# A change to a kernel

A Trainium2 kernel in raw Bass. Each change is traced through the code before it is run; then its result is given, and at the end why.

## The inputs

From the reference program:

~~~python
kernel_name = 'mk_macaron_d1_jaxref_r8_23a6ed'
~~~

The reference program's inputs, by name, type and shape:

~~~text
L0_attn_x: float32 [8, 1024, 128]
L0_attn_ln_scale: float32 [128]
L0_attn_ln_bias: float32 [128]
L0_attn_W_hidden: float32 [128, 512]
L0_attn_b_hidden: float32 [512]
L0_attn_W_qk: float32 [128, 128]
L0_attn_b_qk: float32 [128]
L0_attn_os_weight: float32 [2, 128]
L0_attn_os_bias: float32 [2, 128]
L0_attn_W_out: float32 [256, 128]
L0_attn_b_out: float32 [128]
L0_ffn_gate_w: float32 [8, 128]
L0_ffn_gate_b: float32 [8]
L0_ffn_w1: float32 [8, 128, 176]
L0_ffn_b1: float32 [8, 176]
L0_ffn_w3: float32 [8, 128, 176]
L0_ffn_b3: float32 [8, 176]
L0_ffn_w2: float32 [8, 176, 128]
L0_ffn_b2: float32 [8, 128]
L0_ffn_sw1: float32 [128, 176]
L0_ffn_sb1: float32 [176]
L0_ffn_sw3: float32 [128, 176]
L0_ffn_sb3: float32 [176]
L0_ffn_sw2: float32 [176, 128]
L0_ffn_sb2: float32 [128]
~~~

## The kernel

This version passes the check below. Parts that the changes do not touch are left out, as marked.

~~~python
from contextlib import ExitStack
import numpy as np
import concourse.bass as bass
from concourse import mybir
F32 = mybir.dt.float32
F32R = mybir.dt.float32r
I32 = mybir.dt.int32
ALU = mybir.AluOpType
ACT = mybir.ActivationFunctionType
AX = mybir.AxisListType
B, N, D = 8, 1024, 128
E, H, HID = 8, 176, 256
P = 128
KT = N // P
HALF = N // 2
# ... lines 16 to 18 left out
W_UL, W_A, W_B, EW = UP, 2 * UP, 2 * UP + D, 2 * UP + 3 * D
# ... lines 20 to 22 left out
BROWS = H - P
WS = 2 * HID + D + 2 * D
O_QK, O_OUT = 2 * HID, 2 * HID + D
C_LNS, C_LNB, C_BQK, C_BG, C_QW, C_KW, C_QB, C_KB, C_HB, C_GB = 0, 1, 2, 3, 5, 6, 7, 8, 9, 10
# ... lines 27 to 42 stand in the diff
        self.first_tile = first_tile
        self.first_of_next = f * B + batches[-1] + 1
def make_groups():
    out, k = [], 0
    for f in range(2):
        tile = 0
        for batches in GROUPS[f]:
            out.append(Group(k, f, batches, tile))
            tile += out[-1].n_tiles
            k += 1
# ... lines 53 to 61 stand in the diff
         act_b=14, order=14, rank=15, down=15, select=16, residual=16, prefix=17, place=18,
# ... lines 63 to 69 stand in the diff
           qk=-6, silu_qk=-5, make_q0=-4, v0=-4, make_k0=-3, silu_v0=-3, make_k1=-1, v1=-1, silu_v1=0, make_q1=1,
# ... lines 71 to 75 left out
EXP_START = 50
WEIGHTS = dict(last_a=0, high_a=1, low_a=3, last_e=6, high_e=8, high_down=10, low_e=12, high_s=14, low_s=22)
# ... lines 78 to 84 stand in the diff
            slots.append([])
        slots[k].append(stage)
    def prep(k, i):
# ... lines 88 to 91 left out
        if i % B == g.batches[-1]:
            for s in range(2):
                at(k + steps["place"] + TABLE[i // B] + s, "table", g, s)
    def comb(k, i):
# ... lines 96 to 101 stand in the diff
    for name, k in WEIGHTS.items():
        at(k, "weights", name)
# ... lines 104 to 106 left out
    first, second = [g for g in GS if g.f == 0]
    for n, b in enumerate(first.batches):
        comb(EXP_START + first.n_tiles + EXP_LAG + 1 + 9 * n, b)
    base = EXP_START + len(TILES[0]) + 8
# ... lines 111 to 119 left out
    for b in range(B):
        prep(base + b * ATT_PERIOD + PREP_START, B + b)
# ... lines 122 to 134 stand in the diff
                weights(*a)
            elif stage == "prep":
                prep(*a)
            elif stage == "table":
                table(*a)
            elif stage == "exp":
# ... lines 141 to 146 stand in the diff
                score(*a)
            elif stage in ("value", "value_first") and value:
                value(*a)
EARLY = ("times_g0", "times_g1", "residual0", "residual1", "residual", "times_a", "shift", "place")
LATE = ("times_b",)
def vector_order(stage):
    if stage[0] == "exp":
        return 0
# ... lines 155 to 161 stand in the diff
    def __init__(self, tensor, full, free):
        self.t, self.full, self.free, self.fills, self.uses = tensor, full, free, 0, 0
# ... lines 164 to 167 left out
        self.t, self.full, self.free, self.filled, self.freed = bank.t, bank.full, bank.free, bank.fills, bank.uses
class Tick:
    def __init__(self, sem):
        self.sem, self.n = sem, 0
    def up(self):
        self.n += 1
        return self.sem, 1
COMB = {}
for slot in SLOTS:
# ... lines 177 to 183 stand in the diff
            words = 1
            for s in shape[1:]:
                words *= s
            t = nc.alloc_sbuf_tensor_at(name, shape, dt, offset=top[0])
            top[0] += -(-words * 4 // 64) * 64
            return t
        def sem(name):
            return ctx.enter_context(nc.semaphore(name))
        def ps(name, shape):
            return ctx.enter_context(nc.psum_tensor(name, shape, F32))
        rp = [Bank(ps(f"rp{k}", [P, N])[:, 0:N], sem(f"rp_full{k}"), sem(f"rp_free{k}")) for k in range(2)]
        accs = ps("accs", [P, N])
        acc = [Bank(accs[:, k * HALF:(k + 1) * HALF], sem(f"acc_full{k}"), sem(f"acc_free{k}")) for k in range(2)]
# ... lines 197 to 204 stand in the diff
        top[0] = here
# ... lines 206 to 213 left out
        const = sb("const", [P, NCONST])
        tri, ones = sb("tri", [P, P], F32R), sb("ones", [P, P], F32R)
        zero = sb("zero", [P, ST])
        ident, margin = const[:, K_ID:K_ID + P], const[:, K_MARGIN:K_MARGIN + E * E]
        erow = const[:, K_E:K_E + E]
        st = [sb(f"st{k}", [P, KT, 6]) for k in range(2)]
        mv = [sb(f"mv{k}", [P, KT, 2]) for k in range(4)]
# ... lines 221 to 228 stand in the diff
        mx, sm, rc = sb("mx", [P, KT]), sb("sm", [P, KT]), sb("rc", [P, KT])
        mp = sb("mp", [P, 2, KT * E])
        sel = sb("sel", [P, KT * E], F32R)
        upto = sb("upto", [P, KT * E], F32R)
# ... lines 233 to 239 stand in the diff
        ev, lv = sb("ev", [1, NTMAX]), sb("lv", [1, NTMAX])
        tab = [sb(f"tab{g.k}", [1, 2 * NTMAX + E], I32) for g in GS]
# ... lines 242 to 245 left out
        ms = sb("ms", [P, 2, GMAX * KT * E])
# ... lines 247 to 253 stand in the diff
        here = top[0]
        es_h = [sb(f"es_h{k}", [P, ST], F32R) for k in range(2)]
        es_l = [sb(f"es_l{k}", [P, ST], F32R) for k in range(2)]
        yo = [sb(f"yo{k}", [P, 2, D]) for k in range(4)]
        after = top[0]
        top[0] = here
        ua = [sb(f"ua{k}", [P, N]) for k in range(2)]
        assert top[0] >= after
        over = top[0]
# ... lines 263 to 269 left out
        (axf, ax_l), (kf, k_l), (qf, q_l) = (split(k, N) for k in ("ax_l", "k_l", "q_l"))
        vf = sb("vf", [P, KT * HID])
# ... lines 272 to 277 stand in the diff
        wsf, bvf = sb("wsf", [P, WS]), sb("bvf", [1, HID])
        warm = sb("warm", [P, 1])
        assert max(top[0], end) <= nc.sbuf_usable_end, (top[0], end, nc.sbuf_usable_end)
        x_loaded = [sem(f"x_loaded{b}") for b in range(B)]
        consts_loaded, cols_loaded, wa_loaded, we_loaded, w2_loaded, ws_loaded = (
            sem(k) for k in ("consts_loaded", "cols_loaded", "wa_loaded", "we_loaded", "w2_loaded", "ws_loaded"))
        bv_loaded = sem("bv_loaded")
        spare_done, zero_done, scattered = sem("spare_done"), sem("zero_done"), [sem(f"scattered{k}") for k in range(3)]
# ... lines 286 to 291 stand in the diff
            sem(k) for k in ("wa_ready", "we_ready", "w2_ready", "ws_ready", "bv_ready"))
        norm, route, xsum, tabs = Tick(sem("norm")), Tick(sem("route")), Tick(sem("xsum")), Tick(sem("tabs"))
        xn_done, xna_done, xh_done, lg_done, sl_done = (sem(k) for k in ("xn_done", "xna_done", "xh_done", "lg_done", "sl_done"))
        upto_done = sem("upto_done")
        sel_done, carry_done, idx_done, tab_done, row_done = (
            sem(k) for k in ("sel_done", "carry_done", "idx_done", "tab_done", "row_done"))
# ... lines 298 to 300 left out
        comb_done, bias_done = sem("comb_done"), sem("bias_done")
        axh_done, axl_done, kqf_done, kqh_done, kql_done = (
            sem(k) for k in ("axh_done", "axl_done", "kqf_done", "kqh_done", "kql_done"))
        a_done, av_done = sem("a_done"), sem("av_done")
        use = {}
        def c(k):
            return col[:, k:k + 1]
        def half(t, h):
            return t[:, h * HALF:(h + 1) * HALF]
        def tile(t, k):
            return t[:, k * P:(k + 1) * P]
        def xtile(b, t):
            return X[:, b * N + t * P:b * N + (t + 1) * P]
        def columns(at, width):
            return wb[:, 0:E * EW].rearrange("p (e w) -> p e w", w=EW)[:, :, at:at + width]
        def pair(t, at, width):
# ... lines 317 to 322 stand in the diff
        def slot_rows(t, at):
            return t[bass.ds(at, ST), :].rearrange("(p k) d -> p (k d)", p=P)
        def x_batch(t, b):
# ... lines 326 to 331 stand in the diff
            return 256 * len([j for j in range(i) if xn_no(j) == k])
        block = ctx.enter_context(nc.Block())
        @block.tensor
        def _(pe):
# ... lines 336 to 348 left out
            def take_turn(k):
                turn_next[k] += 1
                return take(turns[k][turn_next[k] % len(turns[k])])
            def product(o, ah, al, bh, bl, start=True, stop=True):
# ... lines 353 to 361 stand in the diff
                pass
            def prep(i, name):
                b, f = i % B, i // B
                mine, big = 2 * f, (None, 1)[f]
                if name in ("turn0", "turn1"):
                    h = int(name[-1])
# ... lines 368 to 374 stand in the diff
                    for h in range(2):
                        u = use["xt", i, h]
                        pe.wait_ge(u.free, u.freed)
# ... lines 378 to 422 left out
            def exp(f, s):
                tiles = TILES[f]
                turned, up = s < len(tiles), 0 <= s - 2 < len(tiles)
                if turned or up:
# ... lines 427 to 429 left out
                    if up:
                        n = BASE[f] + s - 2
                        if s - 2 < 2:
                            pe.wait_ge(use["ex", n].free, use["ex", n].freed)
                        else:
                            pe.wait_ge(esl_done, n + 1 - 2 * (f + 1))
                        if tiles[s - 2][1] == 0:
                            pe.wait_ge(tab_done, tiles[s - 2][0].k + 1)
                            pe.wait_ge(we_ready, 1)
# ... lines 439 to 448 stand in the diff
                        use["up", n] = u
# ... lines 450 to 462 left out
                if 0 <= s - 7 < len(tiles):
# ... lines 464 to 468 left out
                    pe.wait_ge(before.free, before.freed)
                    u = use["y", n] = take_turn(f)
                    for k in range(2):
                        mm(tile(u.t, k), tile(ht[n % 2], k), wd[:, bass.ds(w + W_A, D)], start=True, stop=False)
                        last = mm(tile(u.t, k), tile(ht[n % 2], 2), wd[:, bass.ds(w + W_B + k * D, D)],
# ... lines 474 to 479 stand in the diff
                    pe.wait_ge(kql_done, 4 * b + 2 + m // 2)
# ... lines 481 to 485 left out
            def value(b, m, s):
# ... lines 487 to 504 left out
            def att(b, name):
# ... lines 506 to 536 left out
                elif name in ("project0", "project1"):
# ... lines 538 to 541 left out
                    for t in range(4):
# ... lines 543 to 549 stand in the diff
            act.wait_ge(init_done, 1)
            act_fn(warm[:], zero[:, 0:1], ACT.Silu)
            def weights(name):
# ... lines 553 to 560 left out
                elif name == "high_down":
                    act.wait_ge(w2_loaded, 16)
                    down = wd[:, 0:E * EW].rearrange("p (e w) -> p e w", w=EW)
# ... lines 564 to 614 left out
            def exp(f, s):
# ... lines 616 to 641 left out
                if 0 <= s - 4 < len(tiles):
# ... lines 643 to 650 left out
                    whole, rest = hs[n % 2][:, 0:2 * P], hs[n % 2][:, 2 * P:3 * P]
                    act_fn(two(whole), u3[n % 3][:, :, 0:P], ACT.Silu)
# ... lines 653 to 658 stand in the diff
                    u = use["ax", b, h]
# ... lines 660 to 663 left out
                    act_fn(half(axf, h), u.t, ACT.Identity, bias=c(C_LNB), scale=c(C_LNS)).then_inc(u.free, 1)
# ... lines 665 to 685 left out
            def score(b, m):
# ... lines 687 to 689 left out
                if n == 0:
                    for k in range(4):
                        act.wait_ge(stored[k], 16 * len(range(k, BASE[1], 4)))
                if n >= 2:
                    act.wait_ge(av_done, n - 1)
# ... lines 695 to 701 stand in the diff
            x_at, norm_at = {}, {}
# ... lines 703 to 718 left out
            def rstd(key, one, two, steps):
# ... lines 720 to 736 left out
                    last.then_inc(*norm.up())
# ... lines 738 to 748 stand in the diff
                if name == "last_a":
                    dve.wait_ge(wa_loaded, 32)
                    v.tensor_tensor(ra[:], ra[:], la[:], ALU.subtract).then_inc(moved, 1)
                    dve.wait_ge(consts_loaded, 16)
# ... lines 753 to 777 left out
            def wide(t):
# ... lines 779 to 784 stand in the diff
                rk = te(rank[:, at * KT * E:(at + 1) * KT * E])
# ... lines 786 to 793 left out
                elif name in ("norm0", "norm1"):
                    h = int(name[-1])
                    k = xn_no(i)
                    if h == 0:
                        if scattered_by(i, k):
# ... lines 799 to 805 stand in the diff
                    dve.wait_ge(xh_done, 2 * i + h + 1)
                    v.tensor_tensor(half(xt_l, h), u.t, half(xt_h, h).bitcast(F32), ALU.subtract).then_inc(u.free, 1)
                elif name == "shift":
# ... lines 809 to 811 left out
                    v.tensor_reduce(dn[:], both, AX.X, ALU.add).then_inc(u.free, 1)
# ... lines 813 to 856 left out
                elif name == "place":
# ... lines 858 to 861 left out
                    v.scalar_tensor_tensor(posf[:], erow.unsqueeze(1).to_broadcast([P, KT, E]), float(g.stride),
                                           te(u.t[:, 0:KT * E]), ALU.mult, ALU.add).then_inc(u.free, 1)
# ... lines 864 to 868 left out
                    else:
# ... lines 870 to 875 stand in the diff
                    dve.wait_ge(route.sem, route.n)
                    if g.k >= 2 and b == g.batches[0]:
                        for k in range(3):
                            dve.wait_ge(scattered[k], scattered_by(GS[g.k - 2].first_of_next, k))
# ... lines 880 to 887 stand in the diff
                    dve.wait_ge(route.sem, route.n)
                    v.tensor_reduce(w12[i][:], mp[:].rearrange("p j (t e) -> p (j t) e", e=E), AX.X, ALU.add)\
                        .then_inc(*route.up())
                elif name == "times_a":
                    u, third = use["first_a", i], use["third_a", i]
                    dve.wait_ge(third.free, third.freed)
# ... lines 894 to 905 left out
            def table(g, k):
# ... lines 907 to 937 left out
                v.tensor_scalar(lv[:], lv[:], float(ST), None, ALU.mult).then_inc(*tabs.up())
                dve.wait_ge(tabs.sem, tabs.n)
                v.scalar_tensor_tensor(t[:, 0:n], ev[:], float(g.stride), lv[:], ALU.mult, ALU.add)
# ... lines 941 to 946 stand in the diff
                dve.wait_ge(tabs.sem, tabs.n)
                v.scalar_tensor_tensor(sh[:], sh[:], float(ST), eo[:], ALU.mult, ALU.subtract).then_inc(*tabs.up())
# ... lines 949 to 963 left out
            def exp(f, s):
                tiles = TILES[f]
                x_tile, up = 0 <= s - 1 < len(tiles), 0 <= s - 3 < len(tiles)
                if x_tile:
# ... lines 968 to 970 left out
                    if up:
                        dve.wait_ge(u3_done, BASE[f] + s - 2)
                    last = v.tensor_tensor(two(es_l[n % 2]), pair(u.t, UP, P), two(es_h[n % 2]).bitcast(F32), ALU.subtract)
                    if up:
# ... lines 975 to 980 stand in the diff
                    dve.wait_ge(u3_done, n + 1)
                    if x_tile:
                        dve.wait_ge(esl_done, BASE[f] + s - 2 * (f + 1))
                    v.tensor_tensor(u3[n % 3][:], pair(u.t, 0, H), u3[n % 3][:], ALU.mult).then_inc(u.free, 1)
                if 0 <= s - 8 < len(tiles):
# ... lines 986 to 994 stand in the diff
                b, at = i % B, 4 * COMB[i] + s
                dve.wait_ge(gathered[at % 4], 64 * (at // 4 + 1))
                dve.wait_ge(*x_at[b])
                for j in range(2):
                    for q in range(2):
                        t = 2 * s + q
                        last = v.scalar_tensor_tensor(xtile(b, t), yg[:, at % 4, q, j, :], w12[i][:, j * KT + t:j * KT + t + 1],
                                                      xtile(b, t), ALU.mult, ALU.add)
                    if j == 0:
                        last.then_inc(*xsum.up())
# ... lines 1005 to 1010 stand in the diff
# ... lines 1011 to 1056 left out
                elif name in ("residual0", "residual1"):
# ... lines 1058 to 1061 left out
                    part = X[:, b * N + h * HALF:b * N + (h + 1) * HALF]
                    v.tensor_tensor(part, u.t, part, ALU.add).then_inc(u.free, 1)
                    x_at[b] = (u.free, u.freed)
                elif name == "add_bias":
# ... lines 1066 to 1072 stand in the diff
            gp.memset(zero[:], 0.0).then_inc(init_done, 1)
            for k in range(3):
                gp.memset(xn[k][:], 1.0)
            for k in range(2):
                rest = two(hs[k][:, 2 * P:3 * P])
                gp.memset(rest[:, :, BROWS + 1:64], 0.0)
                last = gp.memset(rest[:, :, BROWS:BROWS + 1], 1.0)
# ... lines 1080 to 1097 stand in the diff
                    return
                g = group_of(i)
                at = 4 * COMB[i] + s
                if s == 0:
                    pool.wait_ge(row_done, g.k + 1)
                    done = BASE[g.f] + g.first_tile + g.n_tiles
                    for k in range(4):
                        pool.wait_ge(stored[k], 16 * len(range(k, done, 4)))
                if at >= 4:
                    pool.wait_ge(comb_done, at - 3)
                for q in range(2):
                    for j in range(2):
                        place = bass.IndirectOffsetOnAxis(ap=row[g.k][:, g.batches.index(i % B), j, 2 * s + q:2 * s + q + 1], axis=0)
                        gp.indirect_dma_start(out=yg[:, at % 4, q, j, :], out_offset=None, in_=ys[g.k], in_offset=place)\
# ... lines 1112 to 1118 stand in the diff
                sp.dma_start(X[:, b * N:(b + 1) * N], x_batch(x, b)).then_inc(x_loaded[b], 16)
            load_x(0)
            sp.dma_start(ra[:], raw_a).then_inc(wa_loaded, 16)
            sp.dma_start(la[:], last_a).then_inc(wa_loaded, 16)
            sp.dma_start(const[:], consts).then_inc(consts_loaded, 16)
            sp.dma_start(col[:], cols).then_inc(cols_loaded, 16)
            load_x(1)
            sp.dma_start(re[:], raw_e).then_inc(we_loaded, 16)
            sp.dma_start(le[:], last_e).then_inc(we_loaded, 16)
            sp.dma_start(r2[:], raw2).then_inc(w2_loaded, 16)
            sp.dma_start(wsf[:], wsmall).then_inc(ws_loaded, 16)
            sp.dma_start(bvf[:], bv_in).then_inc(bv_loaded, 16)
            for b in range(2, B):
# ... lines 1132 to 1139 stand in the diff
                pass
            def table(g, k):
                if k == 0:
                    return
                sp.wait_ge(tab_done, g.k + 1)
# ... lines 1145 to 1151 stand in the diff
                if j == 0:
                    for k in range(3):
                        sp.wait_ge(scattered[k], scattered_by(g.f * B + g.batches[-1] + 1, k))
                    sp.wait_ge(zero_done, 16 * E * (g.k + 1))
                    sp.wait_ge(spare_done, 16 * len(GS))
# ... lines 1157 to 1170 stand in the diff
                    sp.wait_ge(u.free, u.freed)
# ... lines 1172 to 1184 stand in the diff
           L0_ffn_gate_b, L0_ffn_w1, L0_ffn_b1, L0_ffn_w3, L0_ffn_b3, L0_ffn_w2, L0_ffn_b2, L0_ffn_sw1,
# ... lines 1186 to 1188 left out
    def arr(a):
        return np.ascontiguousarray(a, np.float32)
    def zeros(*shape):
        return np.zeros(shape, np.float32)
    def with_bias(w, b):
        rows = np.concatenate([w[:D - 1], b.reshape(1, -1)])
        last = np.concatenate([np.repeat(w[D - 1:], D - 1, axis=0), zeros(1, w.shape[1])])
# ... lines 1196 to 1201 left out
    raw_a, last_a = with_bias(np.concatenate([s1, s3, arr(L0_ffn_gate_w).T, ends], axis=1),
                              np.concatenate([c1, c3, zeros(E), ends_b]))
    raw_e, last_e = with_bias(np.concatenate([a for e in range(E) for a in (w1[e], w3[e])], axis=1),
                              np.concatenate([a for e in range(E) for a in (b1[e], b3[e])]))
    downs, biases = list(w2) + [s2], list(b2) + [c2]
    rest = [np.concatenate([w[P:], b.reshape(1, D), zeros(64 - BROWS - 1, D)] * 2) for w, b in zip(downs, biases)]
    raw2 = np.concatenate([w[:P] for w in downs] + rest, axis=1)
    osw, osb, bh = arr(L0_attn_os_weight), arr(L0_attn_os_bias), arr(L0_attn_b_hidden)
    one = zeros(P)
    one[BROWS] = 1.0
    one_cols = [L0_attn_ln_scale, L0_attn_ln_bias, L0_attn_b_qk, bh[HID:HID + P], bh[HID + P:],
                osw[0], osw[1], osb[0], osb[1], one]
# ... lines 1214 to 1229 stand in the diff
            for k, a in arrays.items()]
    out = nc.dram_tensor("out", (B, N, D), F32, kind="ExternalOutput").ap()
    build(nc, *args, out)
    got = run_bass_kernel_spmd(nc, [arrays], core_ids=[0])
    return got.results[0]["out"]
~~~

## The check

Each version is built for the chip and then run in the instruction-level simulator with its race detector on. The run must end, and the outputs must be finite and agree with the reference within bounds. A version can fail by a data race, a semaphore race, a deadlock, NaN or inf, wrong values, a read of memory that it has not written, or a refusal by the build. The simulator fills memory that was never written with NaN and refuses most reads of bytes that still belong to an earlier tile.

## Change 1, to the kernel above

~~~diff
--- before.py
+++ after.py
@@ -27,16 +27,19 @@
 C_BOR = C_GB + E
 NCOL = C_BOR + D
 ST = 256
-GROUPS = [[[0, 1, 2, 3], [4, 5, 6, 7]], [[0, 1, 2, 3], [4, 5, 6, 7]]]
+GROUPS = [[[0, 1, 2, 3], [4, 5, 6, 7]], [[0, 1, 2, 3, 4], [5, 6, 7]]]
 NTMAX = 48
 K_ID, K_MARGIN, K_TRI, K_ONES, K_E, K_J = 0, P, P + E * E, 2 * P + E * E, 3 * P + E * E, 3 * P + E * E + E
 K_STEP = K_J + NTMAX
-NCONST = K_STEP + KT * E
+K_TOKEN = K_STEP + KT * E
+XW = D + 2
+NCONST = K_TOKEN + KT
 class Group:
     def __init__(self, k, f, batches, first_tile):
         self.k, self.f, self.batches = k, f, batches
         self.cap = len(batches) * N
         self.stride = self.cap + ST
+        self.width = XW if f else D
         self.n_tiles = 2 * self.cap // ST + E - 1
         self.spare = E * self.stride
         self.rows = self.spare + (E - 1) * ST
@@ -53,9 +56,11 @@
     return out
 GS = make_groups()
 GMAX = max(len(g.batches) for g in GS)
+TRASH, N_EMPTY = 2 * GMAX * N, (2 * E - 1) * ST
 TILES = [[(g, j) for g in GS if g.f == f for j in range(g.n_tiles)] for f in range(2)]
 BASE = [0, len(TILES[0])]
 EXP_LAG = 10
+SENT_RING, INFO_RING, SUM_RING = 8, 16, 12
 PREP = [
     dict(stats0=0, stats1=1, rstd=2, root=3, norm0=6, norm1=7, turn0=7, split0=8, turn1=8, split1=9, logits=10, third_a=10,
          third=11, shift=11, first_a=11, silu=12, times_a=12, rest=12, third_b=13, act_a=13, softmax=13, times_b=13,
@@ -63,7 +68,7 @@
          weights=19),
     dict(stats0=0, stats1=1, rstd=2, root=3, norm0=4, norm1=5, turn0=6, split0=7, turn1=8, split1=9, logits=10,
          third_a=11, shift=11, silu=12, third=12, first_a=13, softmax=13, times_a=14, order=14, rank=15, act_a=15,
-         select=16, rest=16, third_b=17, times_b=17, prefix=17, act_b=18, place=18, down=19, residual=20, weights=20),
+         select=16, rest=16, third_b=17, times_b=17, prefix=17, act_b=18, weights=17, place=18, down=19, residual=20, second=23),
 ]
 TABLE = [1, 6]
 ATT = dict(stats=-21, rstd=-18, norm0=-13, norm1=-12, turn0=-11, scale0=-10, split0=-9, turn1=-9, scale1=-8, split1=-7,
@@ -78,7 +83,7 @@
 def group_of(i):
     return next(g for g in GS if g.f == i // B and i % B in g.batches)
 def schedule():
-    rank = ["exp", "score", "value", "att", "weights", "prep", "table", "value_first", "comb"]
+    rank = ["exp", "score", "value", "att", "weights", "prep", "table", "value_first", "comb", "sum"]
     slots = []
     def at(k, *stage):
         while len(slots) <= k:
@@ -96,6 +101,13 @@
         for s in range(4):
             at(k + 2 * s, "comb", i, "collect", s)
             at(k + 2 * s + 3, "comb", i, "add", s)
+    def sums(k, g, lag):
+        n = 0
+        for b in g.batches:
+            for s in range(4):
+                at(k + n, "sum", B + b, "load", s)
+                at(k + n + lag, "sum", B + b, "add", s)
+                n += 1
     def experts(k, f):
         for s in range(len(TILES[f]) + EXP_LAG):
             at(k + s, "exp", f, s)
@@ -122,13 +134,11 @@
     base += 8 * ATT_PERIOD
     experts(base, 1)
     first, second = [g for g in GS if g.f == 1]
-    for n, b in enumerate(first.batches):
-        comb(base + first.n_tiles + EXP_LAG + 1 + 9 * n, B + b)
-    for n, b in enumerate(second.batches):
-        comb(base + len(TILES[1]) + EXP_LAG + 8 * n, B + b)
+    sums(base + first.n_tiles + EXP_LAG + 8, first, 3)
+    sums(base + len(TILES[1]) + EXP_LAG + 8, second, SUM_RING)
     return [sorted(slot, key=lambda stage: rank.index(stage[0])) for slot in slots]
 SLOTS = schedule()
-def run(weights, prep, table, exp, comb, att, score=None, value=None, order=None):
+def run(weights, prep, table, exp, comb, sums, att, score=None, value=None, order=None):
     for slot in SLOTS:
         for stage, *a in sorted(slot, key=order) if order else slot:
             if stage == "weights":
@@ -141,6 +151,8 @@
                 exp(*a)
             elif stage == "comb":
                 comb(*a)
+            elif stage == "sum":
+                sums(*a)
             elif stage == "att":
                 att(*a)
             elif stage == "score" and score:
@@ -155,7 +167,7 @@
     name = stage[2] if stage[0] in ("att", "prep") else ""
     if name in EARLY:
         return 1
-    return 3 if name in LATE or stage[0] == "prep" and name in ("split0", "split1") else 4 if stage[0] == "comb" else 2
+    return 3 if name in LATE or stage[0] == "prep" and name in ("split0", "split1") else 4 if stage[0] in ("comb", "sum") else 2
 def scalar_order(stage):
     return stage[0] == "score"
 class Bank:
@@ -177,7 +189,8 @@
     for stage in slot:
         if stage[0] == "comb" and stage[2:] == ("collect", 0):
             COMB[stage[1]] = len(COMB)
-def build(nc, x, cols, consts, raw_a, last_a, raw_e, last_e, raw2, wsmall, bv_in, out):
+SUMS = {B + b: n for n, b in enumerate(b for g in GS if g.f for b in g.batches)}
+def build(nc, x, cols, consts, raw_a, last_a, raw_e, last_e, raw2, wsmall, bv_in, empty, out):
     with ExitStack() as ctx:
         top = [-(-nc.sbuf_base // 64) * 64]
         def sb(name, shape, dt=F32):
@@ -197,8 +210,8 @@
         m0 = Bank(ps("m0", [P, HALF])[:, 0:HALF], sem("m0_full"), sem("m0_free"))
         m1 = Bank(ps("m1", [P, HALF])[:, 0:HALF], sem("m1_full"), sem("m1_free"))
         turns = [[m0, m1, acc[0], acc[1]], [m0, acc[0], acc[1]], [m1]]
-        xs = [nc.dram_tensor(f"xs{g.k}", (g.rows, D), F32).ap() for g in GS]
-        ys = [nc.dram_tensor(f"ys{g.k}", (g.n_tiles * ST, D), F32).ap() for g in GS]
+        xs = [nc.dram_tensor(f"xs{g.k}", (g.rows, g.width), F32).ap() for g in GS]
+        ys = [nc.dram_tensor(f"ys{g.k}", (TRASH + N_EMPTY if g.f else g.n_tiles * ST, D), F32).ap() for g in GS]
         X = sb("X", [P, B * N])
         here = top[0]
         wd = sb("wd", [P, NB])
@@ -221,8 +234,8 @@
         ri = [sb(f"ri{k}", [P, KT], I32) for k in range(4)]
         vv = [sb(f"vv{k}", [P, KT]) for k in range(4)]
         t1, t2 = sb("t1", [P, KT]), sb("t2", [P, KT])
-        xn = [sb(f"xn{k}", [P, N]) for k in range(3)]
-        xna = xn[2]
+        xn = [sb(f"xn{k}", [P, KT * XW]) for k in range(3)]
+        xna = xn[2][:, 0:N]
         xt_h, xt_l = sb("xt_h", [P, N], F32R), sb("xt_l", [P, N], F32R)
         lg, sl, dn, ex, sc, bi, posf = (sb(k, [P, KT, E]) for k in ("lg", "sl", "dn", "ex", "sc", "bi", "posf"))
         rank = sb("rank", [P, GMAX * KT * E])
@@ -233,7 +246,7 @@
         carry = sb("carry", [P, E], F32R)
         w12 = [sb(f"w12_{i}", [P, 2 * KT]) for i in range(2 * B)]
         idx = [sb(f"idx{k}", [P, GMAX, 2, KT], I32) for k in range(2)]
-        row = [sb(f"row{g.k}", [P, GMAX, 2, KT], I32) for g in GS]
+        row = [sb(f"row{g.k}", [P, GMAX, 2, KT], I32) for g in GS if g.f == 0]
         cnt, tf, cum, sh, eo = (sb(k, [P, E]) for k in ("cnt", "tf", "cum", "sh", "eo"))
         ti = sb("ti", [P, E], I32)
         shift = sb("shift", [P, 2 * GMAX * KT])
@@ -247,7 +260,9 @@
         top[0] = here
         yg = sb("yg", [P, 4, 2, 2, D])
         assert 2 * NTMAX * E + 2 * GMAX * KT * E <= 16 * D
-        xld = [sb(f"xld{k}", [P, ST]) for k in range(4)]
+        xld = [sb(f"xld{k}", [P, 2 * XW]) for k in range(4)]
+        ids = [sb(f"ids{k}", [P, 2], I32) for k in range(INFO_RING)]
+        factor = [sb(f"factor{k}", [P, 2]) for k in range(INFO_RING)]
         u3 = [sb(f"u3_{k}", [P, 2, H]) for k in range(3)]
         hs = [sb(f"hs{k}", [P, 3 * P]) for k in range(2)]
         ht = [sb(f"ht{k}", [P, 3 * P]) for k in range(2)]
@@ -272,6 +287,9 @@
         gate = [sb(f"gate{k}", [P, N]) for k in range(2)]
         end = top[0]
         top[0] = over
+        yz = sb("yz", [P, SUM_RING * 4 * D])
+        assert SUM_RING * 4 * D <= 6 * N and SENT_RING * ST <= KT * HID
+        top[0] = over
         ra, la = sb("ra", [P, NA]), sb("la", [P, NA])
         re, le = sb("re", [P, E * UP]), sb("le", [P, E * UP])
         r2 = sb("r2", [P, 2 * (E + 1) * D])
@@ -286,6 +304,9 @@
         loaded = [sem(f"loaded{k}") for k in range(4)]
         stored = [sem(f"stored{k}") for k in range(4)]
         gathered = [sem(f"gathered{k}") for k in range(4)]
+        sent = [sem(f"sent{k}") for k in range(SENT_RING)]
+        collected = [sem(f"collected{k}") for k in range(SUM_RING)]
+        info_done, second_done, sum_done = sem("info_done"), sem("second_done"), sem("sum_done")
         out_stored = sem("out_stored")
         init_done, cast_done, moved, w_hi = sem("init_done"), sem("cast_done"), sem("moved"), sem("w_hi")
         wa_ready, we_ready, w2_ready, ws_ready, bv_ready = (
@@ -317,6 +338,8 @@
             return t[:].rearrange("p (k w) -> p k w", k=2)[:, :, at:at + width]
         def two(t):
             return t[:].rearrange("p (k w) -> p k w", k=2)
+        def leaving(m):
+            return vf[:, m % SENT_RING * ST:(m % SENT_RING + 1) * ST]
         def downs(k, first, n):
             at = (k * (E + 1) + first) * D
             return r2[:, at:at + n * D].rearrange("p (e w) -> p e w", w=D)
@@ -326,6 +349,8 @@
             return t[b].rearrange("(p t) d -> p (t d)", p=P)
         def by_tile(t):
             return t[:].rearrange("p (e t) -> p t e", e=E)
+        def xn_tile(i, t, width):
+            return xn[xn_no(i)][:, t * XW:t * XW + width]
         def xn_no(i):
             return i % 3 if i < B else i % 2
         def scattered_by(i, k):
@@ -353,9 +378,9 @@
                 mm(o, ah, bh, start=start, stop=False)
                 mm(o, al, bh, start=False, stop=False)
                 return mm(o, ah, bl, start=False, stop=stop)
-            def turn(u, src, n):
+            def turn(u, src, n, stride=P):
                 for k in range(n):
-                    last = nc.tensor.transpose(tile(u.t, k), tile(src, k), ident)
+                    last = nc.tensor.transpose(tile(u.t, k), src[:, k * stride:k * stride + P], ident)
                 last.then_inc(u.full, 1)
                 return u
             def weights(name):
@@ -368,7 +393,7 @@
                     if i == 0 and h == 0:
                         pe.wait_ge(consts_loaded, 16)
                     pe.wait_ge(xn_done, 2 * i + h + 1)
-                    use["xt", i, h] = turn(take_turn(mine), half(xn[xn_no(i)], h), 4)
+                    use["xt", i, h] = turn(take_turn(mine), xn[xn_no(i)][:, 4 * h * XW:], 4, XW)
                 elif name == "logits":
                     if i == 0:
                         pe.wait_ge(wa_ready, 1)
@@ -439,10 +464,11 @@
                     u = take_rp()
                     if turned:
                         n = BASE[f] + s
+                        width = tiles[s][0].width
                         use["ex", n] = u
                         for k in range(2):
                             at = k * HALF + UP
-                            last = nc.tensor.transpose(u.t[:, at:at + P], tile(xld[n % 4], k), ident)
+                            last = nc.tensor.transpose(u.t[:, at:at + P], xld[n % 4][:, k * width:k * width + P], ident)
                     if up:
                         n = BASE[f] + s - 2
                         g, j = tiles[s - 2]
@@ -474,6 +500,8 @@
                                   start=False, stop=True)
                     last.then_inc(u.full, 1)
             def comb(i, what, s):
+                pass
+            def sums(i, what, s):
                 pass
             def score(b, m):
                 if m in (0, 2, 4):
@@ -543,7 +571,7 @@
                         for k in range(2):
                             last = mm(tile(u.t, t), tile(half(gate[h], k), t), tile(wo, k), start=(k == 0), stop=(k == 1))
                     last.then_inc(u.full, 1)
-            run(weights, prep, table, exp, comb, att, score, value)
+            run(weights, prep, table, exp, comb, sums, att, score, value)
         @block.scalar
         def _(act):
             act_fn = nc.scalar.activation
@@ -653,6 +681,8 @@
                     act_fn(two(rest)[:, :, 0:BROWS], u3[n % 3][:, :, P:H], ACT.Silu).then_inc(hs_done, 1)
             def comb(i, what, s):
                 pass
+            def sums(i, what, s):
+                pass
             def att(b, name):
                 if name in ("scale0", "scale1"):
                     h = int(name[-1])
@@ -695,7 +725,7 @@
                 act_fn(ua[m % 2][:], u.t[:], ACT.Relu, scale=1.0 / N).then_inc(u.free, 1)
                 act.wait_ge(u.free, u.freed)
                 act_fn(ua[m % 2][:], ua[m % 2][:], ACT.Square).then_inc(a_done, 1)
-            run(weights, prep, table, exp, comb, att, score, order=scalar_order)
+            run(weights, prep, table, exp, comb, sums, att, score, order=scalar_order)
         @block.vector
         def _(dve):
             v = nc.vector
@@ -738,11 +768,11 @@
                 norm_at[key] = norm.n
             def low(o, a, high):
                 return v.tensor_tensor(o, a, high.bitcast(F32), ALU.subtract)
-            def normed(b, key, dst, width, h):
+            def normed(b, key, dst, width, h, stride=P):
                 m, r = mv[mv_of[key] % 4], ri[mv_of[key] % 4]
                 dve.wait_ge(norm.sem, norm_at[key])
                 for t in range(4 * h, 4 * h + 4):
-                    last = v.tensor_scalar(tile(dst, t)[:, 0:width], xtile(b, t)[:, 0:width], m[:, t, 0:1],
+                    last = v.tensor_scalar(dst[:, t * stride:t * stride + width], xtile(b, t)[:, 0:width], m[:, t, 0:1],
                                            r[:, t:t + 1].bitcast(F32), ALU.subtract, ALU.mult)
                 return last
             def weights(name):
@@ -779,6 +809,11 @@
                 return t[:].unsqueeze(2).to_broadcast([P, KT, E])
             def te(t):
                 return t.rearrange("p (t e) -> p t e", e=E)
+            def mark(i, j):
+                at = group_of(i).batches.index(i % B)
+                beside = xn[xn_no(i)][:].rearrange("p (t w) -> p t w", w=XW)
+                v.tensor_copy(beside[:, :, D + 1], w12[i][:, j * KT:(j + 1) * KT])
+                return v.tensor_scalar(beside[:, :, D], const[:, K_TOKEN:K_TOKEN + KT], float(2 * N * at + j), None, ALU.add)
             def prep(i, name):
                 b, g = i % B, group_of(i)
                 at = g.batches.index(b)
@@ -799,7 +834,7 @@
                             dve.wait_ge(scattered[k], scattered_by(i, k))
                         else:
                             dve.wait_ge(init_done, 2)
-                    normed(b, ("prep", i), xn[k], D - 1, h).then_inc(xn_done, 1)
+                    normed(b, ("prep", i), xn[k], D - 1, h, XW).then_inc(xn_done, 1)
                 elif name in ("split0", "split1"):
                     h = int(name[-1])
                     u = use["xt", i, h]
@@ -870,6 +905,9 @@
                         dve.wait_ge(carry_done, i)
                         v.tensor_tensor(carry[:], carry[:].bitcast(F32), red, ALU.add).then_inc(carry_done, 1)
                     dve.wait_ge(u.free, u.freed)
+                    if g.f:
+                        dve.wait_ge(route.sem, route.n)
+                        mark(i, 0)
                     for j in range(2):
                         last = v.scalar_tensor_tensor(te(mp[:, j, :]), rk, float(j), posf[:], ALU.is_equal, ALU.mult)
                     last.then_inc(*route.up())
@@ -880,8 +918,11 @@
                     v.tensor_reduce(idx[g.k % 2][:, at].rearrange("p j t -> p (j t)"),
                                     mp[:].rearrange("p j (t e) -> p (j t) e", e=E), AX.X, ALU.max)\
                         .then_inc(idx_done, 1)
+                elif name == "second":
+                    dve.wait_ge(scattered[xn_no(i)], scattered_by(i, xn_no(i)) + 128)
+                    mark(i, 1).then_inc(second_done, 1)
                 elif name == "weights":
-                    dve.wait_ge(idx_done, i + 1)
+                    dve.wait_ge(idx_done, i + 1 - g.f)
                     for j in range(2):
                         last = v.scalar_tensor_tensor(te(mp[:, j, :]), rk, float(j), sc[:], ALU.is_equal, ALU.mult)
                     last.then_inc(*route.up())
@@ -941,6 +982,8 @@
                 v.tensor_scalar(t[:, n:2 * n], ev[:], float(E - 1), float(EW), ALU.min, ALU.mult)
                 v.scalar_tensor_tensor(t[:, 2 * n:2 * n + E], erow[0:1], float(g.stride), cnt[0:1], ALU.mult, ALU.add)\
                     .then_inc(tab_done, 1)
+                if g.f:
+                    return
                 nb = len(g.batches) * KT
                 v.tensor_tensor(sh[:], cum[:], tf[:], ALU.subtract)
                 v.tensor_scalar(eo[:], erow, float(g.stride), None, ALU.mult).then_inc(*tabs.up())
@@ -975,6 +1018,10 @@
                         last.then_inc(esl_done, 1)
                     else:
                         last.then_inc(u.free, 1)
+                    if f:
+                        rows, r = xld[n % 4][:].rearrange("p (k w) -> p k w", w=XW), (n - BASE[1]) % INFO_RING
+                        v.tensor_copy(ids[r][:], rows[:, :, D])
+                        v.tensor_copy(factor[r][:], rows[:, :, D + 1]).then_inc(info_done, 1)
                 if up:
                     n = BASE[f] + s - 3
                     u = use["up", n]
@@ -986,9 +1033,20 @@
                     n = BASE[f] + s - 8
                     u = use["y", n]
                     dve.wait_ge(u.full, u.filled)
-                    if n >= 4:
-                        dve.wait_ge(stored[n % 4], 16 * (n // 4))
-                    v.tensor_copy(yo[n % 4][:], u.t[:, 0:2 * D].rearrange("p (k d) -> p k d", k=2)).then_inc(u.free, 1)
+                    got = u.t[:, 0:2 * D].rearrange("p (k d) -> p k d", k=2)
+                    if f == 0:
+                        if n >= 4:
+                            dve.wait_ge(stored[n % 4], 16 * (n // 4))
+                        v.tensor_copy(yo[n % 4][:], got).then_inc(u.free, 1)
+                    else:
+                        m = n - BASE[1]
+                        if m == 0:
+                            dve.wait_ge(av_done, 8 * B)
+                        if m >= SENT_RING:
+                            dve.wait_ge(sent[m % SENT_RING], 32 * (m // SENT_RING))
+                        dve.wait_ge(info_done, m + 1)
+                        v.tensor_tensor(two(leaving(m)), got, factor[m % INFO_RING][:].unsqueeze(2).to_broadcast([P, 2, D]),
+                                        ALU.mult).then_inc(u.free, 1)
             def comb(i, what, s):
                 if what == "collect":
                     return
@@ -1005,6 +1063,18 @@
                         dve.wait_ge(xsum.sem, xsum.n)
                 last.then_inc(comb_done, 1)
                 x_at[b] = (comb_done, at + 1)
+            def sums(i, what, s):
+                if what == "load":
+                    return
+                b, at = i % B, 4 * SUMS[i] + s
+                dve.wait_ge(collected[at % SUM_RING], 16 * (at // SUM_RING + 1))
+                dve.wait_ge(*x_at[b])
+                part = two(X[:, b * N + 2 * s * P:b * N + 2 * (s + 1) * P])
+                got = yz[:, at % SUM_RING * 4 * D:(at % SUM_RING + 1) * 4 * D].rearrange("p (q j d) -> p q j d", q=2, j=2)
+                v.tensor_tensor(part, got[:, :, 0, :], part, ALU.add).then_inc(*xsum.up())
+                dve.wait_ge(xsum.sem, xsum.n)
+                v.tensor_tensor(part, got[:, :, 1, :], part, ALU.add).then_inc(sum_done, 1)
+                x_at[b] = (sum_done, at + 1)
             def att(b, name):
                 if name == "stats":
                     stats(b, ("att", b), range(KT))
@@ -1066,7 +1136,7 @@
                     part = X[:, b * N:(b + 1) * N].rearrange("p (t d) -> p t d", d=D)
                     v.tensor_tensor(part, part, col[:, C_BOR:C_BOR + D].unsqueeze(1).to_broadcast([P, KT, D]), ALU.add)\
                         .then_inc(bias_done, 1)
-            run(weights, prep, table, exp, comb, att, order=vector_order)
+            run(weights, prep, table, exp, comb, sums, att, order=vector_order)
         @block.gpsimd
         def _(pool):
             gp = nc.gpsimd
@@ -1080,18 +1150,34 @@
             last.then_inc(init_done, 1)
             def weights(name):
                 pass
+            def scatter(i, j):
+                g = group_of(i)
+                for t in range(KT):
+                    at = bass.IndirectOffsetOnAxis(ap=idx[g.k % 2][:, g.batches.index(i % B), j, t:t + 1], axis=0)
+                    gp.indirect_dma_start(out=xs[g.k], out_offset=at, in_=xn_tile(i, t, g.width), in_offset=None)\
+                        .then_inc(scattered[xn_no(i)], 16)
             def prep(i, name):
-                b, g = i % B, group_of(i)
+                g = group_of(i)
                 if name == "place":
                     pool.wait_ge(idx_done, i + 1)
-                    for j in range(2):
-                        for t in range(KT):
-                            at = bass.IndirectOffsetOnAxis(ap=idx[g.k % 2][:, g.batches.index(b), j, t:t + 1], axis=0)
-                            gp.indirect_dma_start(out=xs[g.k], out_offset=at, in_=tile(xn[xn_no(i)], t), in_offset=None)\
-                                .then_inc(scattered[xn_no(i)], 16)
+                    scatter(i, 0)
+                    if g.f == 0:
+                        scatter(i, 1)
+                elif name == "second":
+                    pool.wait_ge(second_done, i - B + 1)
+                    scatter(i, 1)
             def table(g, k):
                 pass
             def exp(f, s):
+                if f and 0 <= s - 9 < len(TILES[f]):
+                    m = s - 9
+                    u = use["y", BASE[f] + m]
+                    pool.wait_ge(u.free, u.freed)
+                    for k in range(2):
+                        at = bass.IndirectOffsetOnAxis(ap=ids[m % INFO_RING][:, k:k + 1], axis=0)
+                        gp.indirect_dma_start(out=ys[TILES[f][m][0].k], out_offset=at, in_=tile(leaving(m), k), in_offset=None)\
+                            .then_inc(sent[m % SENT_RING], 16)
+            def sums(i, what, s):
                 pass
             def comb(i, what, s):
                 if what == "add":
@@ -1112,7 +1198,7 @@
                             .then_inc(gathered[at % 4], 16)
             def att(b, name):
                 pass
-            run(weights, prep, table, exp, comb, att)
+            run(weights, prep, table, exp, comb, sums, att)
         @block.sync
         def _(sp):
             def load_x(b):
@@ -1132,8 +1218,11 @@
                 load_x(b)
             sp.wait_ge(init_done, 1)
             for g in GS:
-                rest = xs[g.k][g.spare:g.rows, :].rearrange("(k p r) d -> p k (r d)", p=P, r=2)
-                sp.dma_start(rest, zero[:].unsqueeze(1).to_broadcast([P, E - 1, ST])).then_inc(spare_done, 16)
+                if g.f:
+                    sp.dma_start(xs[g.k][g.spare:g.rows, :], empty[E * ST:N_EMPTY, :]).then_inc(spare_done, 16)
+                else:
+                    rest = xs[g.k][g.spare:g.rows, :].rearrange("(k p r) d -> p k (r d)", p=P, r=2)
+                    sp.dma_start(rest, zero[:].unsqueeze(1).to_broadcast([P, E - 1, ST])).then_inc(spare_done, 16)
             def weights(name):
                 pass
             def prep(i, name):
@@ -1145,7 +1234,10 @@
                 for e in range(E):
                     at = 2 * NTMAX + e
                     first = sp.value_load(tab[g.k][0:1, at:at + 1], min_val=0, max_val=g.rows - ST)
-                    sp.dma_start(slot_rows(xs[g.k], first), zero[:]).then_inc(zero_done, 16)
+                    if g.f:
+                        sp.dma_start(xs[g.k][bass.ds(first, ST), :], empty[e * ST:(e + 1) * ST, :]).then_inc(zero_done, 16)
+                    else:
+                        sp.dma_start(slot_rows(xs[g.k], first), zero[:]).then_inc(zero_done, 16)
             def load(f, at):
                 g, j = TILES[f][at]
                 n = BASE[f] + at
@@ -1157,14 +1249,16 @@
                 if n >= 4:
                     before = use["ex", n - 4]
                     sp.wait_ge(before.full, before.filled)
+                if f and at >= 4:
+                    sp.wait_ge(info_done, at - 3)
                 first = sp.value_load(tab[g.k][0:1, j:j + 1], min_val=0, max_val=g.rows - ST)
-                sp.dma_start(xld[n % 4][:], slot_rows(xs[g.k], first)).then_inc(loaded[n % 4], 16)
+                sp.dma_start(xld[n % 4][:, 0:2 * g.width], slot_rows(xs[g.k], first)).then_inc(loaded[n % 4], 16)
             def exp(f, s):
                 tiles = TILES[f]
                 for at in (range(4) if s == 0 else (s + 3,)):
                     if at < len(tiles):
                         load(f, at)
-                if 0 <= s - 9 < len(tiles):
+                if f == 0 and 0 <= s - 9 < len(tiles):
                     n = BASE[f] + s - 9
                     g, j = tiles[s - 9]
                     u = use["y", n]
@@ -1172,13 +1266,27 @@
                     sp.dma_start(ys[g.k][j * ST:(j + 1) * ST, :].rearrange("(p k) d -> p (k d)", p=P), yo[n % 4][:].rearrange("p k d -> p (k d)"))\
                         .then_inc(stored[n % 4], 16)
             def comb(i, what, s):
-                if i >= B and what == "add" and s % 2:
-                    b, h = i - B, s // 2
-                    sp.wait_ge(comb_done, 4 * COMB[i] + s + 1)
+                pass
+            def sums(i, what, s):
+                b, g, at = i % B, group_of(i), 4 * SUMS[i] + s
+                if what == "load":
+                    if b == g.batches[0] and s == 0:
+                        sp.wait_ge(av_done, 8 * B)
+                        for k in range(SENT_RING):
+                            sp.wait_ge(sent[k], 32 * len(range(k, g.first_tile + g.n_tiles, SENT_RING)))
+                    if at >= SUM_RING:
+                        sp.wait_ge(sum_done, at - SUM_RING + 1)
+                    first = 2 * N * g.batches.index(b)
+                    mine = ys[g.k][first:first + 2 * N, :].rearrange("(p r) d -> p (r d)", p=P)
+                    ring = slice(at % SUM_RING * 4 * D, (at % SUM_RING + 1) * 4 * D)
+                    sp.dma_start(yz[:, ring], mine[:, 4 * D * s:4 * D * (s + 1)]).then_inc(collected[at % SUM_RING], 16)
+                elif s % 2:
+                    h = s // 2
+                    sp.wait_ge(sum_done, at + 1)
                     sp.dma_start(half(x_batch(out, b), h), half(X[:, b * N:(b + 1) * N], h)).then_inc(out_stored, 16)
             def att(b, name):
                 pass
-            run(weights, prep, table, exp, comb, att)
+            run(weights, prep, table, exp, comb, sums, att)
             sp.wait_ge(out_stored, 32 * B)
 def kernel(L0_attn_x, L0_attn_ln_scale, L0_attn_ln_bias, L0_attn_W_hidden, L0_attn_b_hidden, L0_attn_W_qk,
            L0_attn_b_qk, L0_attn_os_weight, L0_attn_os_bias, L0_attn_W_out, L0_attn_b_out, L0_ffn_gate_w,
@@ -1214,16 +1322,19 @@
     cols = np.concatenate([arr(a).reshape(P, 1) for a in one_cols]
                           + [np.repeat(arr(a).reshape(1, -1), P, axis=0) for a in (L0_ffn_gate_b, L0_attn_b_out)], axis=1)
     margin = np.triu(np.full((E, E), np.finfo(np.float32).tiny, np.float32)).reshape(1, E * E)
+    empty = zeros(N_EMPTY, XW)
+    empty[:, D] = TRASH + np.arange(N_EMPTY)
     consts = np.concatenate([np.eye(P, dtype=np.float32), np.repeat(margin, P, axis=0),
                              np.triu(np.ones((P, P), np.float32), 1) - 1, np.ones((P, P), np.float32),
                              np.repeat(np.arange(E, dtype=np.float32).reshape(1, E), P, axis=0),
                              np.repeat(np.arange(NTMAX, dtype=np.float32).reshape(1, NTMAX), P, axis=0),
-                             np.tile((np.arange(KT) > 0).astype(np.float32), (P, E))], axis=1)
+                             np.tile((np.arange(KT) > 0).astype(np.float32), (P, E)),
+                             2 * np.arange(N, dtype=np.float32).reshape(P, KT)], axis=1)
     wo = arr(L0_attn_W_out).reshape(2, P, D).transpose(1, 0, 2).reshape(P, 2 * D)
     wsmall = np.concatenate([arr(L0_attn_W_hidden), arr(L0_attn_W_qk), wo], axis=1)
     arrays = {
         "x": arr(L0_attn_x), "cols": arr(cols), "consts": arr(consts), "raw_a": raw_a, "last_a": last_a,
-        "raw_e": raw_e, "last_e": last_e, "raw2": arr(raw2), "wsmall": arr(wsmall), "bv_in": bh[:HID].reshape(1, HID),
+        "raw_e": raw_e, "last_e": last_e, "raw2": arr(raw2), "wsmall": arr(wsmall), "bv_in": bh[:HID].reshape(1, HID), "empty": empty,
     }
     nc = bacc.Bacc("TRN2", target_bir_lowering=False, num_devices=1)
     args = [nc.dram_tensor(k, a.shape, mybir.dt.from_np(a.dtype), kind="ExternalInput").ap()
~~~

### Trace

1. Diff inventory.
- Constants: groups of pass 1 become five and three batches, `K_TOKEN`, `XW`=130, `NCONST` +8, `width`, `TRASH`, `N_EMPTY`, and rings 8, 16 and 12.
- `PREP[1]`: `weights` moves to 17 and `second`=23 is new.
- Schedule: `sums` replaces `comb` for pass 1.
- DRAM: pass-1 `xs` rows get 130 words, pass-1 `ys` gets trash rows, and `empty` is an input.
- SBUF: `xn` and `xld` are wider, `ids`, `factor` and `yz` are new, and `row` exists for pass 0 only.
- Semaphores: `sent`, `collected`, `info_done`, `second_done`, `sum_done`.
- PE: strided transposes.
- DVE: `mark`, `second`, early `weights`, early table return, id and factor copies, a multiply into `leaving`, and `sums`.
- Pool: the scatter in two halves, and result scatters.
- SP: empty rows, loads, sum loads, output stores.
- Host: `empty` and token constants.

2. Sizes. Group 2 has cap 5120, stride 5376 and `n_tiles` = 40+7 = 47, within `NTMAX`=48. Group 3 has cap 3072 and 31 tiles. `TILES[1]` has 78. `TRASH` = 10240 and `N_EMPTY` = 15*256 = 3840, so `ys` has 14080 rows. The last empty id is 14079, in bounds. The `yg` assertion gives 768+640 = 1408 <= 2048. `yz` takes 12*512 = 6144 = 6*N words, and `leaving` takes 8*256 = 2048 = KT*HID. Both assertions hold.

3. Do ids lead to the rows the sum reads? `mark` writes 2*(8p+t) + 2048*at + j. The reader takes `"(p r) d -> p (r d)"` with 16 rows a partition, so row 16p+2t+j sits at r=2t+j. Piece s covers r=4s..4s+3, viewed `(q j d)`, which is t=2s+q. This matches `X`. For at=4, p=127, t=7, j=1: 8192+2046+1 = 10239, just under `TRASH`. All are exact in fp32.

4. Can two empty rows collide in a scatter? Tails use `empty[e*ST:(e+1)*ST]` and spares use rows 2048..3839 (1792 rows, equal to 7*256). Only an expert's last tile reaches its tail. At least 40 tiles hold tokens, so at most seven spare tiles are used. Every id is distinct. Factors there are 0 on finite results, so no NaN arises.

5. Strided `xn`. Normed tiles go to t*130, width 127, and column 127 keeps the memset 1.0. The transpose takes `xn[...][:, 4*h*XW:]` at k*130, width 128. For h=1, k=3 the start is 910 and the end 1038 <= 1040. `mark` touches columns 128 and 129 only, outside the PE reads. Attention's `xna` lies in `xn[2]`, which pass 1 never selects (`i % 2`).

6. Early `weights`. It waits `idx_done` >= i, which from i=9 on is the previous batch's last read of `mp`. Its reduce increments `route`, and `place` has `dve.wait_ge(route.sem, route.n)` before `mark` and before rewriting `mp`. So `w12` is complete when copied. Are `rank` and `sc` complete at slot 17? Their writers and waits at 13 to 16 are in left-out lines. `select` at 16 already depends on the rank, so a wait before it is expected but not printed. This stays a small open risk.

7. Two-half scatter. Eight DMAs of 16 give 128. `second` waits `scattered_by(i,k) + 128`, which only the first half can meet, since Pool starts the second half after `second_done` >= i-7. Then `mark(i,1)` rewrites the columns with no DMA reading them. Norm of i+2 waits for 256 more, so both halves are done. On DVE, `second` at 23 must precede norm0 of i+2 at 2*period+4. The period is left out, but ten slots suffice. The table begins at 18+6 = 24, after `second`.

8. Load ring. `sp.dma_start(xld...)` for at>=4 waits both `before.full` and `info_done` >= at-3, which is tile at-4's copy. In SP slot s tile s+3 needs tile s-1, copied in DVE slot s. That is no cycle. Pass-0 loads use width 128 with transposes at k*128, and pass 1 uses 130 with k*130. The DVE copies follow the split that consumes the PE's full bank, hence after the load.

9. Id ring. Tile 0: `ids[0]` is written in slot 1, and Pool sends it in slot 9. Tile 16 rewrites `ids[0]` in slot 17. Tile 8's multiply in slot 16 waits `sent[0]` >= 32, both DMAs of tile 0. That is earlier in DVE order, so the rewrite is safe by one slot. The same holds for m=30 against 46: slot 46 waits for 30, and slot 47 rewrites. `factor` is read in slot m+8 after `info_done` >= m+1.

10. `leaving` and Pool. Tile 0 waits `av_done` >= 64, after the last attention product, before overwriting `vf`. Tile m>=8 waits its slot's previous pair. Pool waits `u.free` of the multiply. Row 2p+k of a tile pairs with `ids[:,k]` and `tile(leaving(m),k)`. The multiply has one PSUM input and one SBUF input, and its output is fp32 in SBUF. That is legal.

11. Could one `sent` wait be met by the wrong increments? A slot's next pair is issued only after the earlier pair is complete, and waits ask for multiples of 32. No.

12. Sums. Group 2 loads in slots 65..84 from the expert base and adds at 68..87; its last send is at slot 55. Load at=12 waits `sum_done` >= 1, added in slot 68, before slot 77. Group 3 loads in 96..107 and adds from 108. Load at=31 needs 20 sums, done by 87. `collected` counts 16*(at//12+1) with one DMA each. The first load of a group waits `av_done` and all `sent` counts, and 47 tiles give six sends for slots 0..6 and five for 7. `yz` overlies attention operands, finished by then; the exact `split` layout is left out.

13. DVE sums. The first add increments `xsum`, is waited, and then the second add increments `sum_done`. `x_at` orders them behind the residual. SP stores half h after s=1 or 3 with `sum_done` >= at+1. Sixteen stores give 256 = 32*B.

14. Table return. `tab_done` is incremented before `if g.f: return`; only shifts and `row` follow, whose reader was pass-1 `comb`, now absent. The first group's table comes one period later than before. It must precede the experts, three periods after its batch, and the period is not printed.

15. Space and semaphores. Growth is a few KiB, ids and factors being 2 KiB at 64-byte padding. The total cannot be formed. 23 semaphores are added.

16. Weighing. No fault follows from printed lines. The riskiest access is the rewrite of `ids`, closed by `dve.wait_ge(sent[m % SENT_RING], 32 * (m // SENT_RING))`. Next comes `mark(i, 1)`, closed by the +128 wait. The remaining doubts are the hidden period, the early `weights` inputs and the space. The forecast is a pass.

Verdict before the run: it passes the check (chance of passing: 77 in 100).

### Result

The version passed the check. It also gave the right result on a Trainium2 chip.

## Why change 1 passed

A near version failed with a data race:

~~~text
RaceCondition: Single-core race (core 0)
WRITE(ys2) without proper synchronization with prior op WRITE(ys2) that updates sent6 to 96, but this WRITE only waited on sent6 >= 64. Both are SDMA packets (numbered per (queue, engine) ring, over the whole run, in the order their producers registered them): prior is packet #429 on SWDGE queue 0 (qPoolDynamic) engine 8; current is packet #434 on SWDGE queue 0 (qPoolDynamic) engine 8: same ring (engine 8), but no packet from #429 up to (not including) #434 carries DMB or WB, and a bit on the later packet itself orders nothing before it. Remedy: DMB or WB on the earlier packet (or one between  [cut]
[cut]
~~~

From that version to this one (the hunks that bear on the fault; 3 others are left out):

~~~diff
--- before.py
+++ after.py
@@ -58,5 +57,5 @@
 GS = make_groups()
 GMAX = max(len(g.batches) for g in GS)
-TRASH = 2 * GMAX * N
+TRASH, N_EMPTY = 2 * GMAX * N, (2 * E - 1) * ST
 TILES = [[(g, j) for g in GS if g.f == f for j in range(g.n_tiles)] for f in range(2)]
 BASE = [0, len(TILES[0])]
@@ -213,5 +212,5 @@
         turns = [[m0, m1, acc[0], acc[1]], [m0, acc[0], acc[1]], [m1]]
         xs = [nc.dram_tensor(f"xs{g.k}", (g.rows, g.width), F32).ap() for g in GS]
-        ys = [nc.dram_tensor(f"ys{g.k}", (TRASH + ST if g.f else g.n_tiles * ST, D), F32).ap() for g in GS]
+        ys = [nc.dram_tensor(f"ys{g.k}", (TRASH + N_EMPTY if g.f else g.n_tiles * ST, D), F32).ap() for g in GS]
         X = sb("X", [P, B * N])
         here = top[0]
@@ -345,6 +344,4 @@
             at = (k * (E + 1) + first) * D
             return r2[:, at:at + n * D].rearrange("p (e w) -> p e w", w=D)
-        def empty(g):
-            return const[:, K_ZERO:K_ZERO + 2 * XW] if g.f else zero[:]
         def slot_rows(t, at):
             return t[bass.ds(at, ST), :].rearrange("(p k) d -> p (k d)", p=P)
@@ -1221,8 +1218,10 @@
                 load_x(b)
             sp.wait_ge(init_done, 1)
-            sp.wait_ge(consts_loaded, 16)
             for g in GS:
-                rest = xs[g.k][g.spare:g.rows, :].rearrange("(k p r) d -> p k (r d)", p=P, r=2)
-                sp.dma_start(rest, empty(g).unsqueeze(1).to_broadcast([P, E - 1, 2 * g.width])).then_inc(spare_done, 16)
+                if g.f:
+                    sp.dma_start(xs[g.k][g.spare:g.rows, :], empty[E * ST:N_EMPTY, :]).then_inc(spare_done, 16)
+                else:
+                    rest = xs[g.k][g.spare:g.rows, :].rearrange("(k p r) d -> p k (r d)", p=P, r=2)
+                    sp.dma_start(rest, zero[:].unsqueeze(1).to_broadcast([P, E - 1, ST])).then_inc(spare_done, 16)
             def weights(name):
                 pass
@@ -1236,5 +1235,8 @@
                     at = 2 * NTMAX + e
                     first = sp.value_load(tab[g.k][0:1, at:at + 1], min_val=0, max_val=g.rows - ST)
-                    sp.dma_start(slot_rows(xs[g.k], first), empty(g)).then_inc(zero_done, 16)
+                    if g.f:
+                        sp.dma_start(xs[g.k][bass.ds(first, ST), :], empty[e * ST:(e + 1) * ST, :]).then_inc(zero_done, 16)
+                    else:
+                        sp.dma_start(slot_rows(xs[g.k], first), zero[:]).then_inc(zero_done, 16)
             def load(f, at):
                 g, j = TILES[f][at]
@@ -1321,7 +1323,6 @@
                           + [np.repeat(arr(a).reshape(1, -1), P, axis=0) for a in (L0_ffn_gate_b, L0_attn_b_out)], axis=1)
     margin = np.triu(np.full((E, E), np.finfo(np.float32).tiny, np.float32)).reshape(1, E * E)
-    empty = zeros(P, 2, XW)
-    empty[:, :, D] = TRASH + np.arange(ST).reshape(P, 2)
-    empty = empty.reshape(P, 2 * XW)
+    empty = zeros(N_EMPTY, XW)
+    empty[:, D] = TRASH + np.arange(N_EMPTY)
     consts = np.concatenate([np.eye(P, dtype=np.float32), np.repeat(margin, P, axis=0),
                              np.triu(np.ones((P, P), np.float32), 1) - 1, np.ones((P, P), np.float32),
~~~

The weakest place is the set of `ys` rows that padding is scattered to. Every pass-1 tile is sent whole, so partly filled and spare tiles also write. In the near version each expert tail and each spare tile was filled from one pattern, `TRASH + np.arange(ST).reshape(P, 2)`, and `ys` had only `TRASH + ST` rows, so different tiles named the same 256 trash rows.

The message shows such a pair on `ys2`: the prior write takes `sent6` to 96, and the later one had waited only for `sent6 >= 64`. By count, 96 is the third pair on ring slot 6, local tile 22. The later write is likely from one of tiles 23 to 29, because `32 * (m // SENT_RING)` asks for 96 only at tile 30. The ring orders reuse of one `leaving` slot, not the destinations of neighbouring tiles. The DMA page says that two DMAs are not ordered even on one engine and queue, so disjoint rows or a completion wait make this safe.

Here `empty[:, D] = TRASH + np.arange(N_EMPTY)` numbers 3840 rows. Tail e takes `empty[e * ST:(e + 1) * ST, :]`, the spares take `empty[E * ST:N_EMPTY, :]`, and `ys` has `TRASH + N_EMPTY` rows. No two padding rows of a group share a target, and real targets stay below 10240.

The trace in hindsight. The forecast was right. Step 4 decided it: it asked whether empty rows collide and closed that with 2048 tail ids and 1792 spare ids, which are 3840 in all. The weighing in step 16 nevertheless called the `ids` rewrite riskiest, while the near run broke on the trash rows.

Recounts of 47, 31 and 78 tiles, 14080 rows, the `ids` reuse at tiles 16 and 46, the sum slots and 23 semaphores agree.

Steps 6, 7, 12, 14 and 15 leaned on left-out lines: the writers of `rank` and `sc`, the period, the layout of `split`, and the space total. The pass settles the build's space question and, for the simulated schedule, the ordering doubts. The reported run on a chip gave the right result as well.

To carry over. When padded tiles are scattered by stored row ids while several scatters are in flight, check that padding ids are distinct across all tiles between which no wait stands, not just inside one tile. A wait that guards reuse of a source ring slot does not order the destinations of neighbouring slots.
